# A change to a kernel

A Trainium2 kernel in raw Bass. Each change is traced through the code before it is run; then its result is given, and at the end why.

## The inputs

The reference program's inputs, by name, type and shape:

~~~text
x: float32 [8, 256, 512]
ctx_2048: float32 [8, 256, 512]
mask_BxS2_bk0: bool [8, 256]
L0_xattn_q_w: float32 [512, 512]
L0_xattn_q_b: float32 [512]
L0_xattn_k_w: float32 [512, 512]
L0_xattn_k_b: float32 [512]
L0_xattn_v_w: float32 [512, 512]
L0_xattn_v_b: float32 [512]
L0_xattn_k_img_w: float32 [512, 512]
L0_xattn_k_img_b: float32 [512]
L0_xattn_v_img_w: float32 [512, 512]
L0_xattn_v_img_b: float32 [512]
L0_xattn_o_w: float32 [512, 512]
L0_xattn_o_b: float32 [512]
L0_xattn_norm_q_w: float32 [512]
L0_xattn_norm_k_w: float32 [512]
L0_xattn_norm_k_img_w: float32 [512]
L0_ffn_gate_weight: float32 [64, 512]
L0_ffn_w_gate: float32 [64, 512, 192]
L0_ffn_w_up: float32 [64, 512, 192]
L0_ffn_w_down: float32 [64, 192, 512]
L1_ffn_gate_w: float32 [1408, 512]
L1_ffn_up_w: float32 [1408, 512]
L1_ffn_down_w: float32 [512, 1408]
L1_ffn_gate_s: float32 [1408]
L1_ffn_up_s: float32 [1408]
L1_ffn_down_s: float32 [512]
~~~

## The kernel

This version passes the check below. Parts that the changes do not touch are left out, as marked.

~~~python
from contextlib import ExitStack
import numpy as np
import concourse.bass as bass
from concourse import mybir
F32 = mybir.dt.float32
F32R = mybir.dt.float32r
F16 = mybir.dt.float16
I32 = mybir.dt.int32
U32 = mybir.dt.uint32
U8 = mybir.dt.uint8
ALU = mybir.AluOpType
ACT = mybir.ActivationFunctionType
AX = mybir.AxisListType
P = 128
B, S, D = 8, 256, 512
T = B * S
NT = T // P
TPB = S // P
DC = D // P
NH, HD = 16, 32
HG = P // HD
E, K, I = 64, 8, 192
NBLK = T * K // P + E
GB = 4
NTAB = NBLK + 2 * GB
IB = I - P
NWB = 3
WORDS, WORDS_AT = 3, (1, 9, 17, 25)
F, FC = 1408, 1408 // P
LN_EPS, RMS_EPS = 1e-5, 1e-6
LOW_BITS = 0xFFF
SLOT_TOP = 65536.0
class Steps:
    def __init__(self, nc, ctx, name, names, lag=4):
        self.sem, self.names, self.lag, self.at = ctx.enter_context(nc.semaphore(name)), names, lag, 0
    def start(self, eng):
        eng.sem_inc(self.sem, self.lag * len(self.names))
    def done(self, ins, name):
        assert self.names[self.at] == name, (self.names[self.at], name)
        self.at = (self.at + 1) % len(self.names)
        ins.then_inc(self.sem, 1)
    def value(self, unit, name):
        return (unit + self.lag) * len(self.names) + self.names.index(name) + 1
    def wait(self, eng, unit, name):
        eng.wait_ge(self.sem, self.value(unit, name))
def apart(eng, sem):
    eng.sem_inc(sem, 1)
class Chain:
    def __init__(self, nc, ctx, name, eng=None):
        self.sem, self.n, self.eng = ctx.enter_context(nc.semaphore(name)), 0, eng
    def __call__(self, ins):
# ... lines 52 to 205 stand in the diff
    SLOTS, BUFS = UNITS * PAIRS, 4
    slots = range(SLOTS + 5)
    with ExitStack() as ctx:
        sb = lambda name, shape, dt=F32: ctx.enter_context(nc.sbuf_tensor(name, shape, dt))
        ps = lambda name, shape, dt=F32: ctx.enter_context(nc.psum_tensor(name, shape, dt))
        low, tot, inv = [sb(n, [P, BUFS, PAIR, TPB]) for n in ("low", "tot", "inv")]
        prob = sb("prob", [P, BUFS, PAIR, TPB, S])
        probT = sb("probT", [P, 2, HG, TPB, S])
        pS = [ps(f"pS{i}", [P, PAIR, TPB, S]) for i in range(2)]
        pT = [ps(f"pT{j}", [P, TPB, S]) for j in range(PAIR)]
# ... lines 216 to 218 left out
        dveM, dveR = Steps(nc, ctx, "a_dveM", ["M"]), Steps(nc, ctx, "a_dveR", ["R"])
        dveT, actT = Steps(nc, ctx, "a_dveT", ["T0", "T1", "T2"]), Steps(nc, ctx, "a_actT", ["T3"])
        actE, actO = Steps(nc, ctx, "a_actE", ["E"]), Steps(nc, ctx, "a_actO", ["O"])
        poolN = Steps(nc, ctx, "a_poolN", ["N0", "N1"])
        zero, s_zero, s_rest = sb("zero", [P, D]), ctx.enter_context(nc.semaphore("a_zero")), ctx.enter_context(nc.semaphore("a_rest"))
        s_words = ctx.enter_context(nc.semaphore("a_words"))
        HIGHS, LOWS = range(8, 8 + DC), range(12, 12 + DC)
        s_wo, s_high = ctx.enter_context(nc.semaphore("a_wo")), ctx.enter_context(nc.semaphore("a_wo_high"))
        block = ctx.enter_context(nc.Block())
        @block.sync
        def _(eng):
            eng.dma_start(Wraw[:, :, :], a["attn_wT"][3]).then_inc(s_wo, 16)
            rest = y_dram.rearrange("(n p) d -> n p d", p=P)[T * K // P:NBLK]
            eng.wait_ge(s_zero, 1)
            for n in range(NBLK - T * K // P):
                eng.dma_start(rest[n], zero[:, :]).then_inc(s_rest, 16)
            half = DC * F
            eng.dma_start(ffn_gu[:, 0:half], a["ffn_gT"].rearrange("p c f -> p (c f)")).then_inc(s_words, 16)
            eng.dma_start(ffn_gu[:, half:2 * half], a["ffn_uT"].rearrange("p c f -> p (c f)")).then_inc(s_words, 16)
            eng.dma_start(ffn_d, a["ffn_dT"].rearrange("p f d -> p (f d)")).then_inc(s_words, 16)
            eng.wait_ge(s_rest, 16 * (NBLK - T * K // P))
            eng.wait_ge(s_words, 48)
        def place_of(s):
            u, x = divmod(s, PAIRS)
            return u, x, u // DC, u % DC
        def turned(eng, u, j):
            if j < HG - 1:
                dveT.wait(eng, u, f"T{j}")
            else:
                actT.wait(eng, u, "T3")
        @block.tensor
        def _(eng):
            for x in (peS, peT, peO):
                x.start(eng)
            def scores(s):
                u, x, b, g = place_of(s)
                actE.wait(eng, s - 2, "E")
                for h in range(TPB):
                    for i in range(PAIR):
                        rows = bass.ts(x * PAIR + i, HD)
# ... lines 259 to 270 left out
            def products(u):
                b, g = u // DC, u % DC
                actO.wait(eng, u - 2, "O")
                for j in GH:
                    turned(eng, u, j)
                for kt in range(TPB):
                    for j in GH:
                        m = eng.matmul(pO[u % 2][bass.ts(j, HD), :], V[:, b * TPB + kt, g * P + j * HD:g * P + (j + 1) * HD],
                                       probT[:, u % 2, j, kt, :], start=kt == 0, stop=kt == TPB - 1)
                peO.done(m, "O")
# ... lines 281 to 288 left out
        def _(eng):
            for x in (dveM, dveR, dveT):
                x.start(eng)
            for s in slots:
# ... lines 293 to 302 left out
                if 0 <= c < SLOTS:
                    u, x, b, g = place_of(c)
                    for i in range(PAIR):
                        j = x * PAIR + i
                        if j < HG - 1:
                            peT.wait(eng, c, f"T{i}")
# ... lines 309 to 311 left out
        def _(eng):
            for x in (actE, actT, actO):
                x.start(eng)
            for s in slots:
                c = s - 3
                if 0 <= c < SLOTS and c % PAIRS == PAIRS - 1:
                    u, x, b, g = place_of(c)
                    peT.wait(eng, c, f"T{PAIR - 1}")
                    peO.wait(eng, u - 2, "O")
                    actT.done(eng.activation(probT[:, u % 2, HG - 1, :, :], pT[PAIR - 1][:, :, :], ACT.Copy), "T3")
                if s < SLOTS:
                    dveM.wait(eng, s, "M")
                    peT.wait(eng, s - BUFS, f"T{PAIR - 1}")
                    dveR.wait(eng, s - BUFS, "R")
                    for i in range(PAIR):
                        for h in range(TPB):
                            e = eng.activation(prob[:, s % BUFS, i, h, :], pS[s % 2][:, i, h, :], ACT.Exp, bias=low[:, s % BUFS, i, h:h + 1],
                                               scale=-1.0, accum_out=tot[:, s % BUFS, i, h:h + 1])
                    actE.done(e, "E")
                if s in HIGHS:
                    eng.wait_ge(s_wo, 16)
                    eng.activation(Wo[0][:, s - HIGHS[0], :], Wraw[:, s - HIGHS[0], :], ACT.Copy).then_inc(s_high, 1)
# ... lines 334 to 338 left out
        def _(eng):
            poolN.start(eng)
            eng.memset(zero[:, :], 0.0).then_inc(s_zero, 1)
            for s in range(SLOTS):
                dveR.wait(eng, s, "R")
                for i in range(PAIR):
                    w = prob[:, s % BUFS, i, :, :]
                    poolN.done(eng.tensor_tensor(w, w, inv[:, s % BUFS, i, :].unsqueeze(2).to_broadcast([P, TPB, S]), ALU.mult), f"N{i}")
                if s in LOWS:
                    c = s - LOWS[0]
                    eng.wait_ge(s_high, c + 1)
                    eng.tensor_tensor(Wo[1][:, c, :], Wraw[:, c, :], Wo[0][:, c, :].bitcast(F32), ALU.subtract)
# ... lines 351 to 357 left out
def route(nc, a, h_dram, X, qT, Wo, L, mask16, cum16, m8, ident):
    tiles, HBUF = range(NT), 4
    THREE = ((0, 0), (0, 1), (1, 0))
    with ExitStack() as ctx:
        sb = lambda name, shape, dt=F32: ctx.enter_context(nc.sbuf_tensor(name, shape, dt))
        ps = lambda name, shape, dt=F32: ctx.enter_context(nc.psum_tensor(name, shape, dt))
        sem = lambda name: ctx.enter_context(nc.semaphore(name))
        Wr = sb("router_w", [P, DC, E])
        oT = [sb(f"oT_{h}", [P, 2, DC, P], F32R) for h in ("high", "low")]
        h, hT = sb("h", [P, HBUF, D]), sb("hT", [P, 2, DC, P])
        stats, mv, lnp = sb("ln2_stats", [P, 2, 6]), sb("ln2_mv", [P, 2, 2]), sb("ln2_scale_shift", [P, 2, 2])
        minus_half, rest = sb("r_minus_half", [P, 1]), sb("rest", [P, E])
        po, ph, pl = [ps(f"po{i}", [P, D]) for i in range(2)], [ps(f"ph{i}", [P, D]) for i in range(2)], [ps(f"pl{i}", [P, E]) for i in range(2)]
        s_r, s_h, s_half, s_apart = sem("r_r"), [sem(f"r_h{i}") for i in range(HBUF)], sem("r_half"), sem("r_apart")
        peO, peH, peL = Steps(nc, ctx, "r_peO", ["o"]), Steps(nc, ctx, "r_peH", ["hT"]), Steps(nc, ctx, "r_peL", ["l"])
        dveO, dveX = Steps(nc, ctx, "r_dveO", ["oTl"]), Steps(nc, ctx, "r_dveX", ["x", "stats", "mv"])
        dveS = Steps(nc, ctx, "r_dveS", ["shift"])
# ... lines 375 to 377 left out
        block = ctx.enter_context(nc.Block())
        @block.sync
        def _(eng):
            eng.dma_start(Wr[:, :, :], a["router_wT"]).then_inc(s_r, 16)
            for t in tiles:
                actH.wait(eng, t, "h")
                eng.dma_start(h_dram[bass.ts(t, P), :], h[:, t % HBUF, :]).then_inc(s_h[t % HBUF], 16)
            for s in s_h:
                eng.wait_ge(s, 16 * NT // HBUF)
        @block.gpsimd
        def _(eng):
            pool.start(eng)
            eng.memset(minus_half[:, :], -0.5).then_inc(s_half, 1)
            eng.wait_ge(s_half, 1)
            for t in tiles:
                dveX.wait(eng, t, "mv")
                actH.wait(eng, t - 2, "h")
                pool.done(eng.tensor_scalar_add(lnp[:, t % 2, 0:1], mv[:, t % 2, 1:2], LN_EPS), "var")
                pool.wait(eng, t, "var")
                pool.done(eng.tensor_tensor(lnp[:, t % 2, 0:1], lnp[:, t % 2, 0:1], minus_half[:, :], ALU.pow), "rstd")
# ... lines 398 to 443 left out
            def turned(t):
                peH.wait(eng, t, "hT")
                peL.wait(eng, t - 2, "l")
                actT.done(eng.activation(hT[:, t % 2, :, :], ph[t % 2][:, :].rearrange("p (c n) -> p c n", c=DC), ACT.Copy), "hT")
# ... lines 448 to 463 left out
            def residual(t):
                peO.wait(eng, t, "o")
                dveX.done(eng.tensor_tensor(X[:, t, :], po[t % 2][:, :], X[:, t, :], ALU.add), "x")
                dveX.wait(eng, t, "x")
                apart(eng, s_apart)
                dveX.done(eng.bn_stats(stats[:, t % 2, :], X[:, t, :]), "stats")
                dveX.wait(eng, t, "stats")
                pool.wait(eng, t - 2, "var")
                dveS.wait(eng, t - 2, "shift")
                dveX.done(eng.bn_aggr(mv[:, t % 2, :], stats[:, t % 2, :]), "mv")
            def shift(t):
                pool.wait(eng, t, "rstd")
                dveS.done(eng.scalar_tensor_tensor(lnp[:, t % 2, 1:2], mv[:, t % 2, 0:1], -1.0, lnp[:, t % 2, 0:1], ALU.mult, ALU.mult), "shift")
# ... lines 477 to 515 left out
        sb = lambda name, shape, dt=F32: ctx.enter_context(nc.sbuf_tensor(name, shape, dt))
        ps = lambda name, shape, dt=F32: ctx.enter_context(nc.psum_tensor(name, shape, dt))
        sem = lambda name: ctx.enter_context(nc.semaphore(name))
        before, ones16 = sb("before", [P, P], F16), sb("ones16", [P, P], F16)
        nblk, one_e, end, first16 = sb("nblk", [P, E]), sb("one_e", [P, E]), sb("end", [P, E]), sb("first16", [P, E], F16)
        key, key8 = sb("key", [P, NT, E]), sb("key8", [P, NT, K])
        slot_f, blk_f, row_f, step = [sb(n, [P, NT, K]) for n in ("slot_f", "blk_f", "row_f", "step")]
# ... lines 523 to 537 left out
        s_tab, s_tab2, s_apart = sem("l_tab"), sem("l_tab2"), sem("l_apart")
        dveH, actH, peL = Steps(nc, ctx, "l_dveH", ["hot"]), Steps(nc, ctx, "l_actH", ["hot"]), Steps(nc, ctx, "l_peL", ["list"])
        block = ctx.enter_context(nc.Block())
# ... lines 541 to 566 left out
        def _(eng):
            peL.start(eng)
            eng.wait_ge(s_signs, 1)
            eng.matmul(pcnt[:, :], ones16[:, :], cum16[:, NT - 1, :], start=True, stop=True).then_inc(s_count, 1)
            for i in range(2):
                eng.matmul(prank[i][:, :], before[:, :], mask16[:, 8 * i:8 * i + 8, :], start=True, stop=False)
            eng.matmul(prank[0][:, E:8 * E], ones16[:, :], cum16[:, 0:7, :], start=False, stop=False)
            eng.matmul(prank[1][:, :], ones16[:, :], cum16[:, 7:15, :], start=False, stop=False)
            eng.wait_ge(s_first, 1)
            for i in range(2):
                eng.matmul(prank[i][:, :], ones16[:, :], first16[:, :].unsqueeze(1).to_broadcast([P, 8, E]),
                           start=False, stop=True).then_inc(s_slot, 1)
            for t in range(NT):
                dveH.wait(eng, t, "hot")
                actH.wait(eng, t, "hot")
                for k in range(K):
                    m = eng.matmul(plist[:, :], hotr[:, t % 2, k, :], hotb[:, t % 2, k, :], start=t == 0 and k == 0, stop=t == NT - 1 and k == K - 1)
                peL.done(m, "list")
# ... lines 585 to 605 left out
        def _(eng):
            for n in range(NWB):
                W.load(eng, n, n, W.s_landing[n])
            eng.dma_start(Wgu[:, :, :, :].rearrange("p n c f -> p (n c f)").bitcast(F32), ffn_gu).then_inc(s_ffn, 16)
            for n in range(NWB):
                W.landed(eng, W.s_landing[n], 1)
            for n in range(NWB, NWB + 2):
                W.raw_free(eng, n - NWB, s_apart)
                W.load(eng, n, n - NWB, W.s_landing[NWB])
                if n == NWB:
                    W.landed(eng, W.s_landing[NWB], 1)
            eng.wait_ge(s_tab, 1)
            eng.dma_start(tab_dram[0:P, :], tab[:, 0, :]).then_inc(s_tab2, 16)
            eng.dma_start(tab_dram[P:NTAB, :], tab[0:NTAB - P, 1, :]).then_inc(s_tab2, 16)
            eng.wait_ge(s_tab2, 32)
            eng.dma_start(blk_tab[0:1, :], tab_dram.rearrange("(o b) v -> o (b v)", o=1)).then_inc(s_tab2, 16)
            eng.wait_ge(s_tab2, 48)
# ... lines 623 to 691 left out
        sb = lambda name, shape, dt=F32: ctx.enter_context(nc.sbuf_tensor(name, shape, dt))
        sem = lambda name: ctx.enter_context(nc.semaphore(name))
        self.a = a
        self.raw_gu, self.raw_d = sb("raw_gu", [P, NWB * DC, 2 * I]), sb("raw_d", [P, NWB * 2, D])
        self.gu = [sb(f"wgu_{h}", [P, NWB * DC, 2 * I], F32R) for h in ("high", "low")]
        self.d = [sb(f"wd_{h}", [P, NWB * 2, D], F32R) for h in ("high", "low")]
# ... lines 698 to 708 left out
        at = bass.ds(buf * DC, DC)
# ... lines 710 to 712 left out
        at = bass.ds(buf * 2, 2)
# ... lines 714 to 716 left out
        at = bass.ds(buf * DC, DC)
# ... lines 718 to 720 left out
        at = bass.ds(buf * 2, 2)
        eng.tensor_tensor(self.d[1][:, at, :], self.raw_d[:, at, :], self.d[0][:, at, :].bitcast(F32), ALU.subtract).then_inc(self.s_low_d, 1)
    def raw_free(self, eng, n, s_apart):
        for low in (self.s_low_gu, self.s_low_d):
# ... lines 725 to 739 left out
        sb = lambda name, shape, dt=F32: ctx.enter_context(nc.sbuf_tensor(name, shape, dt))
        ps = lambda name, shape, dt=F32: ctx.enter_context(nc.psum_tensor(name, shape, dt))
        sem = lambda name: ctx.enter_context(nc.semaphore(name))
# ... lines 743 to 745 left out
        xg, xT = sb("xg", [P, GB, D], F32R), [sb(f"bxT{h}", [P, 2, DC, P], F32R) for h in "hl"]
        act_g, hid, hidTm, y = sb("act_g", [P, 2, I]), sb("hid", [P, 2, I]), sb("hidTm", [P, 2, 2, P], F32R), sb("y", [P, 2, D])
        px, pg, ph, py = [[ps(f"m_{n}{i}", [P, D]) for i in range(2)] for n in ("x", "g", "h", "y")]
        s_g, s_apart = [sem(f"m_g{u}") for u in range(GB)], sem("m_apart")
# ... lines 750 to 755 left out
        dveX, dveH, dveT = Steps(nc, ctx, "m_dveX", ["xTl"]), Steps(nc, ctx, "m_dveH", ["h"]), Steps(nc, ctx, "m_dveT", ["hTc", "hTl"])
        actX, actS = Steps(nc, ctx, "m_actX", ["xTh"]), Steps(nc, ctx, "m_actS", ["silu"])
# ... lines 758 to 760 left out
        block = ctx.enter_context(nc.Block())
# ... lines 762 to 765 left out
        def begun(eng, b, most=E - NWB):
# ... lines 767 to 903 left out
            def turned(b, u):
                actX.wait(eng, b, "xTh")
                peG.wait(eng, b - 2, "g")
                dveX.done(eng.tensor_tensor(xT[1][:, u % 2, :, :], px[u % 2][:, :].rearrange("p (c n) -> p c n", c=DC),
                                            xT[0][:, u % 2, :, :].bitcast(F32), ALU.subtract), "xTl")
# ... lines 909 to 963 left out
            def turned(b, u):
                peX.wait(eng, b, "xT")
                peG.wait(eng, b - 2, "g")
                actX.done(eng.activation(xT[0][:, u % 2, :, :], px[u % 2][:, :].rearrange("p (c n) -> p c n", c=DC), ACT.Copy), "xTh")
# ... lines 968 to 1006 left out
def finish(nc, a, out, y_dram, X, spares, spare, slot8, w8, Wgu, Wdn, ffn_d, low_bits, s_ffn, ident):
# ... lines 1008 to 1012 left out
    with ExitStack() as ctx:
        sb = lambda name, shape, dt=F32: ctx.enter_context(nc.sbuf_tensor(name, shape, dt))
        ps = lambda name, shape, dt=F32: ctx.enter_context(nc.psum_tensor(name, shape, dt))
        sem = lambda name: ctx.enter_context(nc.semaphore(name))
# ... lines 1017 to 1019 left out
        stats, mv, lnp = sb("n_stats", [P, TPB, 6]), sb("n_mv", [P, TPB, 2]), sb("n_lnp", [P, TPB, 2])
        stats4, mv4, lnp4 = sb("n_stats4", [P, TPB, 6]), sb("n_mv4", [P, TPB, 2]), sb("n_lnp4", [P, TPB, 2])
        xn = spare[0].rearrange("p (i d) -> p i d", i=TPB)
        x3T = spare[1].rearrange("p (i c n) -> p i c n", i=TPB, c=DC)
        x4T = [sb(f"x4T_{h}", [P, DC, S], F32R) for h in ("high", "low")]
        score, nmax, tot, inv = sb("score", [P, TPB, S]), sb("nmax", [P, TPB, 2]), sb("mtot", [P, TPB]), sb("minv", [P, TPB])
# ... lines 1026 to 1028 left out
        hT = [sb(f"hT_{h}", [P, FC, S], F32R) for h in ("high", "low")]
        ones, minus_half = sb("f_ones", [P, 1]), sb("minus_half", [P, TPB])
        odd_f, odd, exact = sb("odd_f", [P, D]), sb("odd", [P, 1]), sb("exact", [1, 1], I32)
        px, pgu, py = [[ps(f"f_{n}{i}", [P, D]) for i in range(2)] for n in ("x", "g", "y")]
        psc, ppT = ps("f_sc", [P, TPB, S]), ps("f_pT", [P, TPB, S])
        s_g, s_m, s_s, s_apart = [[sem(f"f_g{i}_{k}") for k in range(K)] for i in TI], sem("f_m"), sem("f_s"), sem("f_apart")
# ... lines 1035 to 1038 left out
        poolR, poolR4 = Steps(nc, ctx, "f_poolR", ["eps", "rstd"]), Steps(nc, ctx, "f_poolR4", ["eps4", "rstd4"])
# ... lines 1040 to 1042 left out
        dveC = Steps(nc, ctx, "f_dveC", ["neg"] + each("sc", "max", "nmax", "inv", "invv", "x", "st4", "mv4") + ["shift4"] + each("x4Tl"))
        dveH = Steps(nc, ctx, "f_dveH", [f"h{f}" for f in fs])
        dveY = Steps(nc, ctx, "f_dveY", [n for i in TI for n in (f"s{i}", f"o{i}")])
        actC = Steps(nc, ctx, "f_actC", each("n", "x3T", "e", "pT") + each("n4_", "x4Th"))
        actG, actH = Steps(nc, ctx, "f_actG", [f"g{f}" for f in fs]), Steps(nc, ctx, "f_actH", [f"h{f}" for f in fs])
        block = ctx.enter_context(nc.Block())
# ... lines 1049 to 1098 left out
                step.done(eng.tensor_scalar_add(ln[:, :, 0], m[:, :, 1], LN_EPS), "eps" + tag)
                step.wait(eng, b, "eps" + tag)
                step.done(eng.tensor_tensor(ln[:, :, 0], ln[:, :, 0], minus_half[:, :], ALU.pow), "rstd" + tag)
# ... lines 1102 to 1217 left out
        def _(eng):
# ... lines 1219 to 1230 left out
            def moments(b, step, tag, last, written, st, m):
                for i in TI:
                    written.wait(eng, b, last.format(i))
                    apart(eng, s_apart)
                    step.done(eng.bn_stats(st[:, i, :], X[:, b * TPB + i, :]), f"st{tag}{i}")
                for i in TI:
                    step.wait(eng, b, f"st{tag}{i}")
                    apart(eng, s_apart)
                    step.done(eng.bn_aggr(m[:, i, :], st[:, i, :]), f"mv{tag}{i}")
            def scales(b, step, rstd, tag, m, ln):
                rstd.wait(eng, b, "rstd" + tag)
                step.done(eng.scalar_tensor_tensor(ln[:, :, 1], m[:, :, 0], -1.0, ln[:, :, 0], ALU.mult, ALU.mult), "shift" + tag)
# ... lines 1243 to 1249 left out
            def maxima(b):
                dveC.wait(eng, b, "neg")
                peC.wait(eng, b, f"s{TPB - 1}")
                for i in TI:
                    actC.wait(eng, b - 1, f"e{i}")
                    dveC.done(eng.scalar_tensor_tensor(score[:, i, :], psc[:, i, :], D ** -0.5, neg[:, :], ALU.mult, ALU.add), f"sc{i}")
                for i in TI:
                    dveC.wait(eng, b, f"sc{i}")
                    dveC.done(eng.tensor_reduce(nmax[:, i, 0:1], score[:, i, :], axis=AX.X, op=ALU.max), f"max{i}")
                for i in TI:
                    dveC.wait(eng, b, f"max{i}")
                    dveC.done(eng.tensor_scalar_mul(nmax[:, i, 1:2], nmax[:, i, 0:1], -1.0), f"nmax{i}")
            def inverses(b):
                for i in TI:
                    actC.wait(eng, b, f"e{i}")
                    dveC.done(eng.reciprocal(inv[:, i:i + 1], tot[:, i:i + 1]), f"inv{i}")
                for i in TI:
                    dveC.wait(eng, b, f"inv{i}")
                    dveC.done(eng.tensor_tensor(inv[:, i:i + 1], inv[:, i:i + 1], valid[:, bass.ds(b, 1)], ALU.mult), f"invv{i}")
            def add_read(b):
                for i in TI:
                    dveC.wait(eng, b, f"invv{i}")
# ... lines 1272 to 1277 left out
            def low(b):
                for i in TI:
                    actC.wait(eng, b, f"x4Th{i}")
                    at = bass.ts(i, P)
# ... lines 1282 to 1290 left out
            def find_exact():
# ... lines 1292 to 1295 left out
                eng.sem_inc(s_odd, 1)
                eng.wait_ge(s_sum, 1)
                link(eng.tensor_scalar(exact[:, :], psc[0:1, 0, 0:1], 0.0, None, ALU.is_equal))
                eng.sem_inc(s_exact, 1)
            adds = [(i, k) for k in range(K) for i in TI]
            def add(b, which):
# ... lines 1302 to 1346 left out
        def _(eng):
            for x in (actC, actG, actH):
                x.start(eng)
            def norm(b, written, tag, ln, step):
                written.wait(eng, b, "shift" + tag)
# ... lines 1352 to 1365 left out
            def exps(b):
                for i in TI:
                    dveC.wait(eng, b, f"nmax{i}")
                    peC.wait(eng, b - 1, f"pT{i}")
                    dveC.wait(eng, b - 1, f"inv{i}")
# ... lines 1371 to 1382 left out
            def high(b, f):
# ... lines 1384 to 1407 left out
def build(nc, a, out):
    h_dram = nc.dram_tensor("h_rows", (T, D), F32).ap()
    y_dram = nc.dram_tensor("y_rows", (NBLK * P, D), F32).ap()
    tab_dram = nc.dram_tensor("block_table", (NTAB, 2), I32).ap()
    ffn_gu, ffn_d = nc.dram_tensor("ffn_gu_words", (P, 2 * DC * F), F32).ap(), nc.dram_tensor("ffn_d_words", (P, FC * D), F32).ap()
    with ExitStack() as ctx:
        sb = lambda name, shape, dt=F32, ctx=ctx: ctx.enter_context(nc.sbuf_tensor(name, shape, dt))
        X, ident = sb("X", [P, NT, D]), sb("ident", [P, P])
        slot8, w8 = sb("slot8", [P, NT, K], U32), sb("w8", [P, NT, K])
        blk_tok, endb, blk_tab = sb("blk_tok", [P, NTAB], U32), sb("endb", [P, E], I32), sb("blk_tab", [1, 2 * NTAB], I32)
        spares = sb("spares", [P, 2, NT * E])
        spare = [spares[:, i, :] for i in range(2)]
        L = spare[0].rearrange("p (t e) -> p t e", t=NT)
        mask16, cum16 = [spare[1].bitcast(F16).rearrange("p (n t e) -> p n t e", n=2, t=NT)[:, n, :, :] for n in range(2)]
        low_bits = sb("low_bits", [P, D], I32)
# ... lines 1423 to 1429 stand in the diff
        Wgu = sb("ffn_gu", [P, 2, DC, F], F32R)
        s_ffn = ctx.enter_context(nc.semaphore("s_ffn"))
        with ExitStack() as moe:
            W = ExpertWeights(nc, moe, a)
            place(nc, a, W, Wgu, ffn_gu, s_ffn, L, mask16, cum16, m8, slot8, w8, blk_tok, endb, blk_tab, tab_dram)
            experts(nc, h_dram, y_dram, W, Wgu, ffn_d, spares, low_bits, s_ffn, blk_tok, endb, blk_tab, ident)
        Wdn = sb("ffn_d", [P, FC, D], F32R)
        finish(nc, a, out, y_dram, X, spares, spare, slot8, w8, Wgu, Wdn, ffn_d, low_bits, s_ffn, ident)
def lay_out(i):
    f = {k: np.ascontiguousarray(v) for k, v in i.items()}
    chunks = lambda wT: np.ascontiguousarray(wT.reshape(-1, P, wT.shape[-1]).transpose(1, 0, 2))
    tok = f["ctx_2048"].reshape(NT, P, DC, P)
    mem = f["ctx_2048"].reshape(B, S, DC, P)
    down = f["L0_ffn_w_down"]
# ... lines 1444 to 1449 stand in the diff
        "router_wT": chunks(f["L0_ffn_gate_weight"].T),
        "exp_gu": np.ascontiguousarray(gu.reshape(E, DC, P, 2 * I).transpose(0, 2, 1, 3)),
        "exp_d": np.stack([down[:, 0:P], np.concatenate([down[:, P:I]] * 2, axis=1)], axis=2),
        "memT": np.ascontiguousarray(mem.transpose(3, 0, 2, 1)),
        "mem": chunks(f["ctx_2048"].reshape(T, D)),
        "mask": f["mask_BxS2_bk0"],
        "ffn_gT": chunks(f["L1_ffn_gate_w"].T),
        "ffn_uT": chunks(f["L1_ffn_up_w"].T),
# ... lines 1458 to 1472 left out
~~~

## The check

Each version is built for the chip and then run in the instruction-level simulator with its race detector on. The run must end, and the outputs must be finite and agree with the reference within bounds. A version can fail by a data race, a semaphore race, a deadlock, NaN or inf, wrong values, a read of memory that it has not written, or a refusal by the build. The simulator fills memory that was never written with NaN and refuses most reads of bytes that still belong to an earlier tile.

## Change 1, to the kernel above

~~~diff
--- before.py
+++ after.py
@@ -52,154 +52,258 @@
         self.n += 1
         ins.then_inc(self.sem, 1)
         self.eng.wait_ge(self.sem, self.n)
-def project(nc, x_in, ctxT_in, wT_in, rows_in, X, qT, kT, V, ident):
+def project(nc, x_in, xT_in, ctxT_in, wT_in, rows_in, X, qT, kT, V, ident, scratch, spare_row):
+    LAG, TURN = 2, 3
+    tiles, CBUF = range(NT), 2
+    ORDER = (1, 2, 0)
     with ExitStack() as ctx:
         sb = lambda name, shape, dt=F32: ctx.enter_context(nc.sbuf_tensor(name, shape, dt))
         ps = lambda name, shape, dt=F32: ctx.enter_context(nc.psum_tensor(name, shape, dt))
         sem = lambda name: ctx.enter_context(nc.semaphore(name))
-        W = sb("proj_w", [P, 3, DC, D])
-        rows = sb("proj_rows", [P, 6, D])
-        ctxT = sb("ctxT", [P, 2, DC, P])
-        stats, mv = sb("ln1_stats", [P, NT, 6]), sb("ln1_mv", [P, NT, 2])
-        lnp = sb("ln1_scale_shift", [P, NT, 2])
-        rstd, shift = lnp[:, :, 0], lnp[:, :, 1]
-        xn, xnT = sb("xn", [P, 2, D]), sb("xnT", [P, 2, DC, P])
-        xc, lnc = sb("xc", [P, D]), sb("ln1_col", [P, 2])
-        kb, qb, kn, qn, sq = sb("kb", [P, D]), sb("qb", [P, D]), sb("kn", [P, D]), sb("qn", [P, D]), sb("sq", [P, D])
+        with ExitStack() as arriving:
+            raw_w, raw_c, raw_x = [arriving.enter_context(nc.sbuf_tensor(f"raw_{n}", [P, k, DC, w], F32)) for n, k, w in (("w", 3, D), ("c", CBUF, P), ("x", 1, P))]
+        Wl, cl, xl = [sb(f"low_{n}", [P, k, DC, w], F32R) for n, k, w in (("w", 3, D), ("c", CBUF, P), ("x", 1, P))]
+        Wh, ch, xh = [sb(f"high_{n}", [P, k, DC, w], F32R) for n, k, w in (("w", 3, D), ("c", CBUF, P), ("x", 1, P))]
+        kn, qn, q_row, k_row = [scratch[i // 2][:, (i % 2) * D:(i % 2 + 1) * D] for i in range(4)]
+        v_row, w_row, o_row = sb("v_row", [P, D]), sb("w_row", [P, D]), spare_row
+        stats, mv, rstd = sb("ln1_stats", [P, 2, 6]), sb("ln1_mv", [P, 2, 2]), sb("ln1_scale", [P, NT])
         kms, qms, krs, qrs = sb("kms", [P, 2]), sb("qms", [P, 2]), sb("krs", [P, 1]), sb("qrs", [P, 1])
-        pxT, pk, pq, pv, pkT, pqT = [ps(n, [P, D]) for n in ("pxT", "pk", "pq", "pv", "pkT", "pqT")]
-        s_x, s_w, s_rows, s_id = [sem(f"p_x{n}") for n in range(4)], [sem(f"p_w{i}") for i in range(3)], sem("p_rows"), sem("p_id")
-        s_c = [sem(f"p_c{i}") for i in range(2)]
-        s_apart = sem("p_apart")
-        eps, s_eps = sb("rms_eps", [P, 1]), sem("p_eps")
-        s_mv, s_sd, s_ln = sem("p_mv"), sem("p_sd"), sem("p_ln")
-        pe = Steps(nc, ctx, "p_pe", ["xT", "k", "q", "v", "kT", "qT"])
-        dve = Steps(nc, ctx, "p_dve", ["xT", "kb", "qb", "kr", "kn", "qr", "qn", "vb"])
-        act = Steps(nc, ctx, "p_act", ["ksq", "ksd", "qsq", "qsd", "kT", "qT"])
-        pool = Steps(nc, ctx, "p_pool", ["xc", "lnc", "xn", "xb"])
+        eps, minus_half, mean_w = sb("rms_eps", [P, 1]), sb("p_minus_half", [P, 1]), sb("mean_w", [P, P])
+        pk, pv, pkT, pqT = [ps(n, [P, D]) for n in ("pk", "pv", "pkT", "pqT")]
+        pq, squares = [ps(f"pq{i}", [P, D]) for i in range(2)], ps("squares", [P, D])
+        s_w = [[sem(f"p_w{i}_{c}") for c in range(DC)] for i in range(3)]
+        s_x, s_xT, s_c = [sem(f"p_x{n}") for n in range(NT // 4)], sem("p_xT"), [sem(f"p_c{i}") for i in range(CBUF)]
+        s_rows, s_id, s_mean_w, s_eps, s_apart = sem("p_rows"), sem("p_id"), sem("p_mean_w"), sem("p_eps"), sem("p_apart")
+        s_high, s_low, s_mean, s_centred, s_qw = sem("p_w_high"), sem("p_w_low"), sem("p_mean"), sem("p_centred"), sem("p_qw")
+        peK, peV, peQ = [Steps(nc, ctx, "p_pe" + n, [n]) for n in "kvq"]
+        peKT, peQT = [Steps(nc, ctx, "p_pe" + n, [n]) for n in ("kT", "qT")]
+        dveC, dveX, dveV = Steps(nc, ctx, "p_dveC", ["low"]), Steps(nc, ctx, "p_dveX", ["low"]), Steps(nc, ctx, "p_dveV", ["vb"])
+        dveK, dveQ = Steps(nc, ctx, "p_dveK", ["kb", "kr"]), Steps(nc, ctx, "p_dveQ", ["qb", "qr", "qn"])
+        dveS = Steps(nc, ctx, "p_dveS", ["stats", "mv"])
+        actC, actX = Steps(nc, ctx, "p_actC", ["high"]), Steps(nc, ctx, "p_actX", ["high"])
+        actK, actQ = Steps(nc, ctx, "p_actK", ["sq", "sd", "kn"]), Steps(nc, ctx, "p_actQ", ["sq", "sd"])
+        actKT, actQT = Steps(nc, ctx, "p_actKT", ["kT"]), Steps(nc, ctx, "p_actQT", ["qT"])
+        poolR = Steps(nc, ctx, "p_poolR", ["var", "rstd"])
         block = ctx.enter_context(nc.Block())
+        by_chunk = lambda psum: psum[:, :].rearrange("p (c n) -> p c n", c=DC)
         @block.sync
         def _(eng):
-            for n in range(4):
+            def context(t):
+                peV.wait(eng, t - CBUF, "v")
+                eng.dma_start(raw_c[:, t % CBUF, :, :], ctxT_in[t, :, :, :]).then_inc(s_c[t % CBUF], 16)
+            def tokens(t):
+                peQ.wait(eng, t - 1, "q")
+                eng.dma_start(raw_x[:, 0, :, :], xT_in[t, :, :, :]).then_inc(s_xT, 16)
+            def residual(n):
                 eng.dma_start(X[:, 4 * n:4 * n + 4, :],
                               x_in.rearrange("(n t p) d -> n p t d", p=P, t=4)[n]).then_inc(s_x[n], 16)
-            eng.dma_start(W[:, 1, :, :], wT_in[1]).then_inc(s_w[1], 16)
-            with eng.Fori(0, NT // 2) as i:
-                for par in range(2):
-                    t = i * 2 + par
-                    pe.wait(eng, t - 2, "v")
-                    eng.dma_start(ctxT[:, par, :, :], ctxT_in[t, :, :, :]).then_inc(s_c[par], 16)
-        @block.scalar
-        def _(eng):
-            act.start(eng)
-            eng.dma_start(W[:, 0, :, :], wT_in[0]).then_inc(s_w[0], 16)
-            eng.dma_start(rows[:, :, :], rows_in[0:6, :].unsqueeze(0).to_broadcast([P, 6, D])).then_inc(s_rows, 16)
-            eng.dma_start(W[:, 2, :, :], wT_in[2]).then_inc(s_w[2], 16)
-            eng.wait_ge(s_mv, 1)
-            eng.activation(rstd, mv[:, :, 1], ACT.Sqrt).then_inc(s_sd, 1)
-            eng.wait_ge(s_eps, 1)
-            with eng.Fori(0, NT) as t:
-                for x, psum, sbuf in (("k", kb, kms), ("q", qb, qms)):
-                    dve.wait(eng, t, x + "b")
-                    if x == "k":
-                        dve.wait(eng, t - 1, "kr")
-                        dve.wait(eng, t - 1, "qr")
-                    act.done(eng.activation(sq[:, :], psum[:, :], ACT.Square, accum_out=sbuf[:, 0:1]), x + "sq")
-                    act.wait(eng, t, x + "sq")
-                    act.done(eng.activation(sbuf[:, 1:2], sbuf[:, 0:1], ACT.Sqrt, bias=eps[:, 0:1], scale=1.0 / D), x + "sd")
-                for x, psum, dst in (("k", pkT, kT), ("q", pqT, qT)):
-                    pe.wait(eng, t, x + "T")
-                    act.done(eng.activation(dst[:, :, bass.ts(t, P)], psum[:, :].rearrange("p (c n) -> p c n", c=DC),
-                                            ACT.Copy), x + "T")
+            context(0)
+            for c in range(DC):
+                eng.dma_start(raw_w[:, 2, c, :], wT_in[2][:, c, :]).then_inc(s_w[2][c], 16)
+            context(1)
+            residual(0)
+            for t in tiles:
+                if t + CBUF < NT:
+                    context(t + CBUF)
+                if t % 4 == 1 and t + 3 < NT:
+                    residual(t // 4 + 1)
+                tokens(t)
         @block.gpsimd
         def _(eng):
-            pool.start(eng)
+            poolR.start(eng)
+            eng.memset(mean_w[:, :], 1.0 / D).then_inc(s_mean_w, 1)
             eng.memset(ident[:, :], 0.0).then_inc(s_id, 1)
             eng.wait_ge(s_id, 1)
             eng.affine_select(out=ident[:, :], in_=ident[:, :], compare_op=ALU.not_equal, fill=1.0, base=0,
                               pattern=[[-1, P]], channel_multiplier=1).then_inc(s_id, 1)
-            eng.wait_ge(s_ln, 1)
-            eng.wait_ge(s_rows, 16)
-            with eng.Fori(0, NT // 2) as i:
-                for par in range(2):
-                    t = i * 2 + par
-                    pool.wait(eng, t - 1, "xb")
-                    pool.done(eng.tensor_copy(xc[:, :], X[:, t, :]), "xc")
-                    pool.done(eng.tensor_copy(lnc[:, :], lnp[:, t, :]), "lnc")
-                    pool.wait(eng, t, "lnc")
-                    pe.wait(eng, t - 2, "xT")
-                    apart(eng, s_apart)
-                    pool.done(eng.tensor_scalar(xn[:, par, :], xc[:, :], lnc[:, 0:1], lnc[:, 1:2], ALU.mult, ALU.add), "xn")
-                    pool.done(eng.tensor_tensor(X[:, t, :], xc[:, :], rows[:, 5, :], ALU.add), "xb")
+            eng.memset(minus_half[:, :], -0.5).then_inc(s_eps, 1)
+            eng.memset(eps[:, :], RMS_EPS).then_inc(s_eps, 1)
+            eng.wait_ge(s_eps, 2)
+            eng.wait_ge(s_rows, 96)
+            for t in tiles:
+                dveS.wait(eng, t, "mv")
+                poolR.done(eng.tensor_scalar_add(rstd[:, t:t + 1], mv[:, t % 2, 1:2], LN_EPS), "var")
+                poolR.wait(eng, t, "var")
+                poolR.done(eng.tensor_tensor(rstd[:, t:t + 1], rstd[:, t:t + 1], minus_half[:, :], ALU.pow), "rstd")
+                eng.tensor_tensor(X[:, t, :], X[:, t, :], o_row, ALU.add)
         @block.tensor
         def _(eng):
-            pe.start(eng)
-            eng.wait_ge(s_id, 2)
-            for s in s_w:
-                eng.wait_ge(s, 16)
-            with eng.Fori(0, NT // 2) as i:
-                for par in range(2):
-                    t = i * 2 + par
-                    pool.wait(eng, t, "xn")
-                    dve.wait(eng, t - 1, "xT")
+            for x in (peK, peV, peQ, peKT, peQT):
+                x.start(eng)
+            def products(psum, high, low, buf, w, first, ready):
+                for c in range(DC):
+                    if first:
+                        eng.wait_ge(s_low, ORDER.index(w) * DC + c + 1)
+                    for n, r in enumerate((Wh, Wl)):
+                        eng.matmul(psum[:, :], high[:, buf, c, :], r[:, w, c, :], start=c == 0 and n == 0, stop=False)
+                ready()
+                for c in range(DC):
+                    m = eng.matmul(psum[:, :], low[:, buf, c, :], Wh[:, w, c, :], start=False, stop=c == DC - 1)
+                return m
+            def k(t):
+                actC.wait(eng, t, "high")
+                actK.wait(eng, t - 1, "kn")
+                peK.done(products(pk, ch, cl, t % CBUF, 1, t == 0, lambda: dveC.wait(eng, t, "low")), "k")
+            def v(t):
+                dveV.wait(eng, t - 1, "vb")
+                peV.done(products(pv, ch, cl, t % CBUF, 2, t == 0, lambda: None), "v")
+            def q(t):
+                actX.wait(eng, t, "high")
+                dveQ.wait(eng, t - 2, "qn")
+                peQ.done(products(pq[t % 2], xh, xl, 0, 0, t == 0, lambda: dveX.wait(eng, t, "low")), "q")
+            def turn_k(t):
+                actK.wait(eng, t, "kn")
+                actKT.wait(eng, t - 1, "kT")
+                for c in range(DC):
+                    m = eng.transpose(pkT[:, bass.ts(c, P)], kn[:, bass.ts(c, P)], ident[:, :])
+                peKT.done(m, "kT")
+            def turn_q(t):
+                dveQ.wait(eng, t, "qn")
+                actQT.wait(eng, t - 1, "qT")
+                for c in range(DC):
+                    m = eng.transpose(pqT[:, bass.ts(c, P)], qn[:, bass.ts(c, P)], ident[:, :])
+                peQT.done(m, "qT")
+            for s in range(NT):
+                k(s)
+                if s >= TURN:
+                    turn_q(s - TURN)
+                v(s)
+                if s == 0:
+                    eng.wait_ge(s_mean_w, 1)
                     for c in range(DC):
-                        m = eng.transpose(pxT[:, bass.ts(c, P)], xn[:, par, bass.ts(c, P)], ident[:, :])
-                    pe.done(m, "xT")
-                    eng.wait_ge(s_c[par], 16 * (i + 1))
-                    for x, psum, lhs, w, free in (("k", pk, ctxT, 1, "kb"), ("q", pq, xnT, 0, "qb"), ("v", pv, ctxT, 2, "vb")):
-                        if x == "q":
-                            dve.wait(eng, t, "xT")
-                        dve.wait(eng, t - 1, free)
-                        for c in range(DC):
-                            m = eng.matmul(psum[:, :], lhs[:, par, c, :], W[:, w, c, :], start=c == 0, stop=c == DC - 1)
-                        pe.done(m, x)
-                    for x, psum, src in (("k", pkT, kn), ("q", pqT, qn)):
-                        dve.wait(eng, t, x + "n")
-                        act.wait(eng, t - 1, x + "T")
-                        for c in range(DC):
-                            m = eng.transpose(psum[:, bass.ts(c, P)], src[:, bass.ts(c, P)], ident[:, :])
-                        pe.done(m, x + "T")
+                        eng.wait_ge(s_w[0][c], 16)
+                        m = eng.matmul(pq[1][:, :], mean_w[:, :], raw_w[:, 0, c, :], start=c == 0, stop=c == DC - 1)
+                    m.then_inc(s_mean, 1)
+                    eng.wait_ge(s_id, 2)
+                turn_k(s)
+                if s >= LAG:
+                    q(s - LAG)
+            q(NT - 2)
+            turn_q(NT - 3)
+            q(NT - 1)
+            turn_q(NT - 2)
+            turn_q(NT - 1)
+        @block.scalar
+        def _(eng):
+            for x in (actC, actX, actK, actQ, actKT, actQT):
+                x.start(eng)
+            for w in (1, 0):
+                for c in range(DC):
+                    eng.dma_start(raw_w[:, w, c, :], wT_in[w][:, c, :]).then_inc(s_w[w][c], 16)
+                if w == 1:
+                    for i, row in enumerate((q_row, w_row[:, :], k_row, qn, v_row[:, :], o_row)):
+                        eng.dma_start(row, rows_in[i:i + 1, :].to_broadcast([P, D])).then_inc(s_rows, 16)
+            def context(t):
+                eng.wait_ge(s_c[t % CBUF], 16 * (t // CBUF + 1))
+                actC.done(eng.activation(ch[:, t % CBUF, :, :], raw_c[:, t % CBUF, :, :], ACT.Copy), "high")
+            def tokens(t):
+                eng.wait_ge(s_xT, 16 * (t + 1))
+                actX.done(eng.activation(xh[:, 0, :, :], raw_x[:, 0, :, :], ACT.Copy), "high")
+            def weights(w, ready):
+                for c in range(DC):
+                    ready(c)
+                    eng.activation(Wh[:, w, c, :], raw_w[:, w, c, :], ACT.Copy).then_inc(s_high, 1)
+            def deviation(step, t, written, name, x, m):
+                written.wait(eng, t, name)
+                step.done(eng.activation(squares[:, :], x, ACT.Square, accum_out=m[:, 0:1]), "sq")
+                step.wait(eng, t, "sq")
+                step.done(eng.activation(m[:, 1:2], m[:, 0:1], ACT.Sqrt, bias=eps[:, 0:1], scale=1.0 / D), "sd")
+            def turned(step, t, pe, name, dst, psum):
+                pe.wait(eng, t, name)
+                step.done(eng.activation(dst[:, :, bass.ts(t, P)], by_chunk(psum), ACT.Copy), name)
+            context(0)
+            for w in (1, 2):
+                weights(w, lambda c, w=w: eng.wait_ge(s_w[w][c], 16))
+            eng.wait_ge(s_eps, 2)
+            for s in range(NT + TURN):
+                if s >= TURN:
+                    deviation(actQ, s - TURN, dveQ, "qb", pq[(s - TURN) % 2][:, :], qms)
+                    turned(actQT, s - TURN, peQT, "qT", qT, pqT)
+                if s < NT:
+                    deviation(actK, s, dveK, "kb", pk[:, :], kms)
+                if LAG <= s < NT + LAG:
+                    tokens(s - LAG)
+                if s < NT:
+                    dveK.wait(eng, s, "kr")
+                    peKT.wait(eng, s - 1, "kT")
+                    actK.done(eng.activation(kn, pk[:, :], ACT.Copy, scale=krs[:, 0:1]), "kn")
+                if s == 0:
+                    weights(0, lambda c: eng.wait_ge(s_centred, c + 1))
+                if s + 1 < NT:
+                    context(s + 1)
+                if s < NT:
+                    turned(actKT, s, peKT, "kT", kT, pkT)
         @block.vector
         def _(eng):
-            dve.start(eng)
-            link = Chain(nc, ctx, "p_link", eng)
-            for t in range(NT):
-                if t % 4 == 0:
-                    eng.wait_ge(s_x[t // 4], 16)
-                    apart(eng, s_apart)
-                last = eng.bn_stats(stats[:, t, :], X[:, t, :])
-            link(last)
-            for t in range(NT):
-                last = eng.bn_aggr(mv[:, t, :], stats[:, t, :])
-            link(last)
-            link(eng.tensor_scalar_add(mv[:, :, 1], mv[:, :, 1], LN_EPS))
-            eng.sem_inc(s_mv, 1)
-            eng.wait_ge(s_sd, 1)
-            link(eng.reciprocal(rstd, rstd))
-            eng.scalar_tensor_tensor(shift, mv[:, :, 0], -1.0, rstd, ALU.mult, ALU.mult).then_inc(s_ln, 1)
-            eng.wait_ge(s_rows, 16)
-            link(eng.tensor_scalar_mul(rows[:, 3, :], rows[:, 3, :], -HD ** -0.5))
-            link(eng.memset(eps[:, :], RMS_EPS))
-            eng.sem_inc(s_eps, 1)
-            with eng.Fori(0, NT // 2) as i:
-                for par in range(2):
-                    t = i * 2 + par
-                    pe.wait(eng, t, "xT")
-                    pe.wait(eng, t - 2, "q")
-                    dve.done(eng.tensor_copy(xnT[:, par, :, :], pxT[:, :].rearrange("p (c n) -> p c n", c=DC)), "xT")
-                    for x, psum, dst, bias in (("k", pk, kb, 2), ("q", pq, qb, 0)):
-                        pe.wait(eng, t, x)
-                        act.wait(eng, t - 1, x + "sq")
-                        dve.done(eng.tensor_tensor(dst[:, :], psum[:, :], rows[:, bias, :], ALU.add), x + "b")
-                    for x, src, root, inv, dst, w in (("k", kb, kms, krs, kn, 3), ("q", qb, qms, qrs, qn, 1)):
-                        act.wait(eng, t, x + "sd")
-                        dve.done(eng.reciprocal(inv[:, :], root[:, 1:2]), x + "r")
-                        dve.wait(eng, t, x + "r")
-                        pe.wait(eng, t - 1, x + "T")
-                        dve.done(eng.scalar_tensor_tensor(dst[:, :], src[:, :], inv[:, 0:1], rows[:, w, :],
-                                                          ALU.mult, ALU.mult), x + "n")
-                    pe.wait(eng, t, "v")
-                    dve.done(eng.tensor_tensor(V[:, t, :], pv[:, :], rows[:, 4, :], ALU.add), "vb")
+            for x in (dveC, dveX, dveV, dveK, dveQ, dveS):
+                x.start(eng)
+            def context(t):
+                actC.wait(eng, t, "high")
+                dveC.done(eng.tensor_tensor(cl[:, t % CBUF, :, :], raw_c[:, t % CBUF, :, :], ch[:, t % CBUF, :, :].bitcast(F32), ALU.subtract), "low")
+            def tokens(t):
+                actX.wait(eng, t, "high")
+                dveX.done(eng.tensor_tensor(xl[:, 0, :, :], raw_x[:, 0, :, :], xh[:, 0, :, :].bitcast(F32), ALU.subtract), "low")
+            def weights(w):
+                for c in range(DC):
+                    eng.wait_ge(s_high, ORDER.index(w) * DC + c + 1)
+                    eng.tensor_tensor(Wl[:, w, c, :], raw_w[:, w, c, :], Wh[:, w, c, :].bitcast(F32), ALU.subtract).then_inc(s_low, 1)
+            def centred():
+                eng.wait_ge(s_mean, 1)
+                for c in range(DC):
+                    at = raw_w[:, 0, c, :]
+                    eng.tensor_tensor(at, at, pq[1][:, :], ALU.subtract).then_inc(s_centred, 1)
+            def k_bias(t):
+                peK.wait(eng, t, "k")
+                dveK.done(eng.tensor_tensor(pk[:, :], pk[:, :], k_row, ALU.add), "kb")
+            def k_scale(t):
+                actK.wait(eng, t, "sd")
+                dveK.done(eng.reciprocal(krs[:, :], kms[:, 1:2]), "kr")
+            def v_bias(t):
+                peV.wait(eng, t, "v")
+                dveV.done(eng.tensor_tensor(V[:, t, :], pv[:, :], v_row[:, :], ALU.add), "vb")
+            def q_scaled(t):
+                peQ.wait(eng, t, "q")
+                poolR.wait(eng, t, "rstd")
+                dveQ.done(eng.scalar_tensor_tensor(pq[t % 2][:, :], pq[t % 2][:, :], rstd[:, t:t + 1], q_row, ALU.mult, ALU.add), "qb")
+            def q_normed(t):
+                actQ.wait(eng, t, "sd")
+                dveQ.done(eng.reciprocal(qrs[:, :], qms[:, 1:2]), "qr")
+                dveQ.wait(eng, t, "qr")
+                peQT.wait(eng, t - 1, "qT")
+                dveQ.done(eng.scalar_tensor_tensor(qn, pq[t % 2][:, :], qrs[:, 0:1], w_row[:, :], ALU.mult, ALU.mult), "qn")
+            def moments(t):
+                eng.wait_ge(s_x[t // 4], 16)
+                apart(eng, s_apart)
+                dveS.done(eng.bn_stats(stats[:, t % 2, :], X[:, t, :]), "stats")
+                dveS.wait(eng, t, "stats")
+                poolR.wait(eng, t - 2, "var")
+                apart(eng, s_apart)
+                dveS.done(eng.bn_aggr(mv[:, t % 2, :], stats[:, t % 2, :]), "mv")
+            context(0)
+            weights(1)
+            weights(2)
+            eng.wait_ge(s_rows, 96)
+            for s in range(NT + TURN):
+                if s >= TURN:
+                    q_scaled(s - TURN)
+                    q_normed(s - TURN)
+                if s < NT:
+                    k_bias(s)
+                    k_scale(s)
+                if s == 0:
+                    eng.scalar_tensor_tensor(w_row[:, :], qn, -HD ** -0.5, w_row[:, :], ALU.mult, ALU.mult).then_inc(s_qw, 1)
+                    centred()
+                if LAG <= s < NT + LAG:
+                    tokens(s - LAG)
+                if s < NT:
+                    v_bias(s)
+                if s == 0:
+                    weights(0)
+                    eng.wait_ge(s_qw, 1)
+                if s + 1 < NT:
+                    context(s + 1)
+                if 1 <= s <= NT:
+                    moments(s - 1)
 def attend(nc, a, qT, kT, V, Wraw, Wo, ident, y_dram, ffn_gu, ffn_d):
     GH, PAIR, UNITS = range(HG), 2, B * DC
     PAIRS = HG // PAIR
@@ -1423,7 +1527,7 @@
         m8 = low_bits[:, 0:NT * K].bitcast(F32).rearrange("p (t k) -> p t k", t=NT)
         with ExitStack() as first:
             qT, kT, V = sb("qT", [P, DC, T], ctx=first), sb("kT", [P, DC, T], ctx=first), sb("V", [P, NT, D], ctx=first)
-            project(nc, a["x"], a["ctxT"], a["attn_wT"], a["rows"], X, qT, kT, V, ident)
+            project(nc, a["x"], a["xT"], a["ctxT"], a["attn_wT"], a["rows"], X, qT, kT, V, ident, spare, low_bits[:, :].bitcast(F32))
             Wraw, Wo = sb("wo_raw", [P, DC, D], ctx=first), [sb(f"wo_{h}", [P, DC, D], F32R, ctx=first) for h in ("high", "low")]
             attend(nc, a, qT, kT, V, Wraw, Wo, ident, y_dram, ffn_gu, ffn_d)
             route(nc, a, h_dram, X, qT, Wo, L, mask16, cum16, m8, ident)
@@ -1444,6 +1548,7 @@
     gu = np.concatenate([f["L0_ffn_w_gate"], f["L0_ffn_w_up"]], axis=2)
     return {
         "x": f["x"].reshape(T, D),
+        "xT": np.ascontiguousarray(f["x"].reshape(NT, P, DC, P).transpose(0, 3, 2, 1)),
         "ctxT": np.ascontiguousarray(tok.transpose(0, 3, 2, 1)),
         "attn_wT": np.stack([chunks(f["L0_xattn_" + n + "_w"].T) for n in ("q", "k_img", "v_img", "o")]),
         "rows": np.stack([f["L0_xattn_" + n] for n in ("q_b", "norm_q_w", "k_img_b", "norm_k_img_w", "v_img_b", "o_b")]),
~~~

### Trace

1. Hunks, in order.
- `project` gains `xT_in`, `scratch`, `spare_row`. `Fori` loops become unrolled Python loops.
- `raw_w/raw_c/raw_x` are allocated in `arriving`, which closes before `Wl/cl/xl` of equal sizes. `Wh/ch/xh` follow.
- Rows move into `scratch` (spares) and `spare_row` (low_bits).
- PSUM: `pk, pv, pkT, pqT, pq0, pq1, squares`, seven banks.
- New per-stage `Steps`. Every engine's program is rewritten, staggered by LAG=2 and TURN=3.
- The call site passes `a["xT"]`, `spare` and low_bits. `lay_out` adds `"xT"`.

2. Space.
- Outer: X 32768, ident 512, slot8 512, w8 512, blk_tok 800, endb 256, blk_tab 1600, spares 8192, low_bits 2048. That is 47200.
- qT, kT, V add 98304, giving 145504.
- Project: low group 24576+4096+2048=30720, high group 30720, v_row and w_row 4096, stats/mv/rstd 128, six small tensors 32, mean_w 512. That is 66208.
- The sum is 211712 against about 208 KiB. It fits, with 32-byte padding too. PSUM uses 7 of 8 banks.

3. Do the shared bytes of raw and low clash?
- With equal sizes in equal order, `raw_w` lies on `Wl`, `raw_c` on `cl`, and `raw_x` on `xl`, if freed space is handed out again in order.
- `eng.tensor_tensor(Wl[:, w, c, :], raw_w[:, w, c, :], Wh..., ALU.subtract)` is then elementwise in place, after `eng.wait_ge(s_high, ...)` shows ScalarE's copy done.
- Refilling `raw_c` waits for `peV` of t-2, the last reader of `cl`. Refilling `raw_x` waits for `peQ` of t-1.
- The closing lines are those two DMA waits.

4. Arithmetic.
- `mean_w` is 1/D, so the four matmuls into `pq[1]` give the column mean of the q weight on every partition. `centred` subtracts it, so x·(W-mean) equals the centred x times W.
- `q_scaled` multiplies by rstd and adds q_b. `w_row` becomes norm_k·(-HD^-0.5)·norm_q, so `kn` needs no weight of its own.
- The row tuple matches the order in `"rows"`. The formula holds.

5. Operands.
- `k_bias`, `centred`, `q_scaled` and `q_normed` each take one tensor from PSUM and the rest from SBUF. The Trainium skill's PSUM page allows VectorE one PSUM tensor input.
- GpSimd touches only SBUF. ScalarE writes F32 to `squares`. All are legal.

6. First trips.
- ScalarE raises s_high 1–4 (w=1) and 5–8 (w=2). VectorE follows with s_low 1–8. PE's k(0) waits s_low 1–4, v(0) waits 5–8, then the mean matmuls raise s_mean.
- VectorE: `k_bias(0)`, `k_scale(0)` (after actK "sd"), the `w_row` product, then `centred`.
- ScalarE: kn(0), then `weights(0)` on s_centred. VectorE's `weights(0)` raises s_low 9–12. Of ScalarE's compute, PE's turn_k(0) needs only kn(0).
- context(1) follows on ScalarE and VectorE, so k(1) can run. q(0) at s=2 waits s_low 12, so it lies after `centred` has read `pq[1]`, and q(1) follows it on PE. No cycle here.

7. Reuse of small buffers.
- `krs`: kr(t+1) waits sd(t+1), whose count includes kn(t).
- `kms`: sq(t+1) waits kb(t+1), whose count includes kr(t).
- `qn` first holds norm_k. It is read before s_qw and first overwritten at s=3 after `eng.wait_ge(s_qw, 1)`.
- `pk`: k(t) waits kn(t-1). `pq[t%2]`: q(t) waits qn(t-2).
- `mv`: bn_aggr waits poolR "var" of t-2. X is read by bn_stats before the GpSimd add through dveS "mv".
- No unordered pair shows.

8. Middle trip, s=8.
- PE order: k(8), turn_q(5), v(8), turn_k(8), q(6).
- ScalarE order: deviation Q(5), `turned` qT(5), deviation K(8), tokens(6), kn(8), context(9), `turned` kT(8).
- ScalarE's `turned` qT(5) waits for PE turn_q(5), which comes before q(6). q(6) needs tokens(6), later in ScalarE's step. turn_q(5) does not depend on tokens(6), so the step proceeds.
- SyncE at t=6: context(8) waits v(6), then tokens(6) waits q(5), which PE issues at step 7. This advances.

9. The tail: does PE keep that order of turn_q(s-3) before q(s-2)?
- The PE loop ends at s=15 with turn_q(12) and q(13). The printed tail is `q(NT - 2)`, `turn_q(NT - 3)`, `q(NT - 1)`, `turn_q(NT - 2)`, `turn_q(NT - 1)`, that is q(14), turn_q(13), q(15), turn_q(14), turn_q(15). The order is swapped.
- q(14) begins with `actX.wait(eng, t, "high")`. The value is (14+4)·1+0+1 = 19. After the start of 4 and tokens 0 to 13, the semaphore is at 18.
- The nineteenth increment comes from ScalarE's `tokens(14)`, at s=16 under `if LAG <= s < NT + LAG`.
- At s=16 ScalarE first runs `deviation(actQ, 13, ...)`, then `turned(actQT, 13, peQT, ...)`, whose first line is `pe.wait(eng, t, name)`. Value(13) is 18, while turn_q 0 to 12 give 4+13 = 17.
- The eighteenth increment is `peQT.done` in turn_q(13), behind q(14) on PE.
- So PE waits in q(14) for ScalarE's tokens(14), and ScalarE waits in `turned` for PE's turn_q(13).

10. Could anything break that cycle?
- tokens(14) is called nowhere else, and the `s < NT` branches are off at s=16. Each engine's wait stands ahead of the needed instruction in its own queue. PE's pull-ahead covers LDWEIGHTS only, by the tensor engine page, and matmuls stay in program order. VectorE's qn(13) is satisfied by q(13) and deviation Q(13), so it is not involved.
- The cycle is certain on every schedule.

11. Weighing. Space, aliasing, arithmetic and buffer reuse close on the lines quoted. A certain fault is the tail: PE at q(14), ScalarE at `turned` qT(13). The run is expected to stop there after sixteen k/v tiles. A refusal of handles used after `arriving` closes is only a small possibility. The forecast is a deadlock.

Verdict before the run: it deadlocks (chance of passing: 3 in 100).

### Result

The version deadlocked.

~~~text
DeadlockException: Deadlock detected!
simulate(): machine quiescent with 20 timeline(s) still parked — deadlock:
  core 0 I-1079: parked on SemWait { wait: SyncWait { sync_type: semaphore, id: 141, ant_name: Some("p_actX"), wait_mode: sem_ge_imm, wait_value: Some(19), wait_reg: None }, receive_overhead_ns: 12 }
  core 0 I-123: parked on SemWait { wait: SyncWait { sync_type: semaphore, id: 131, ant_name: Some("p_peq"), wait_mode: sem_ge_imm, wait_value: Some(19), wait_reg: None }, receive_overhead_ns: 0 }
  core 0 I-1460: parked on SemWait { wait: SyncWait { sync_type: semaphore, id: 133, ant_name: Some("p_peqT"), wait_mode: sem_ge_imm, wait_value: Some(18), wait_reg: None }, receive_overhead_ns: 8 }
  core 0 I-1891: parked on SemWait { wait: SyncWait { sync_type: semaphore, id: 141, ant_name: Some("p_actX"), wait_mode: sem_ge_imm, wait_value: Some(19), wait_reg: None }, receive_overhead_ns: 7 }
[cut]
~~~

## Why change 1 failed

Another version passed the same check. Against the failing version (the hunks that bear on the fault; 10 others are left out):

~~~diff
--- before.py
+++ after.py
@@ -218,10 +225,14 @@
             for s in range(NT + TURN):
                 if s >= TURN:
                     deviation(actQ, s - TURN, dveQ, "qb", pq[(s - TURN) % 2][:, :], qms)
+                if s == NT:
+                    tokens(NT - 2)
+                    tokens(NT - 1)
+                if s >= TURN:
                     turned(actQT, s - TURN, peQT, "qT", qT, pqT)
                 if s < NT:
                     deviation(actK, s, dveK, "kb", pk[:, :], kms)
-                if LAG <= s < NT + LAG:
+                if LAG <= s < NT:
                     tokens(s - LAG)
                 if s < NT:
                     dveK.wait(eng, s, "kr")
@@ -293,8 +304,11 @@
                 if s == 0:
                     eng.scalar_tensor_tensor(w_row[:, :], qn, -HD ** -0.5, w_row[:, :], ALU.mult, ALU.mult).then_inc(s_qw, 1)
                     centred()
-                if LAG <= s < NT + LAG:
+                if LAG <= s < NT:
                     tokens(s - LAG)
+                if s == NT:
+                    tokens(NT - 2)
+                    tokens(NT - 1)
                 if s < NT:
                     v_bias(s)
                 if s == 0:
~~~

The tail order of the PE program and the ScalarE loop block each other. After the loop PE runs `q(NT - 2)` before `turn_q(NT - 3)`, so q(14) opens with `actX.wait(eng, t, "high")`, value 14+4+1 = 19. ScalarE has done tokens 0 to 13, leaving 4+14 = 18. Its `tokens(14)` comes at s=16, after `turned(actQT, 13, ...)`, which waits for p_peqT 18. PE has turned 0 to 12, giving 17, and turn_q(13) stands behind q(14).

The message shows these: p_actX 19 (likely PE's q(14) and VectorE's `tokens(14)`), p_peqT 18 (ScalarE), and p_peq 19, SyncE's `tokens(15)` waiting for q(14).

The repair puts `tokens(NT - 2)` and `tokens(NT - 1)` ahead of `turned` at `s == NT`, which cures the cycle. Both are needed: turn_q(14) likewise stands behind q(15). VectorE's move fits this new order; by the code the ScalarE move alone breaks the cycle (not run).

The rule comes from the code: a queue cannot pass a wait whose increment stands, on another queue, behind a wait for the first queue's later work. A chip would hang too, since TensorE pulls only LDWEIGHTS ahead and ScalarE is strict FIFO, by the tensor engine page.

The trace in hindsight. Step 9 decided it: 19 against 18 and 18 against 17, both recounted; the awaited values 19 and 18 are in the message. Step 10 rightly ruled out another caller of `tokens(14)`.

One false item, in step 1: "Rows move into `scratch` (spares) and `spare_row`". Only three of the six rows land in scratch (`q_row`, `k_row`, and `qn` at first) and one in `spare_row`; `v_row` and `w_row` are new tiles, as step 2 counted them.

Step 3 rested on a guess, "if freed space is handed out again in order". This version was built and ran as far as the deadlock, so the doubt about handles used after `arriving` closes did not lead to a refusal. No second fault was named.

To carry over. When a staggered loop is unrolled with a hand-written tail, compare the tail's order on each engine with the loop's order, and check for each wait that its increment does not sit behind a wait on the first engine's later work.
